# A change to a kernel

A Trainium2 kernel in raw Bass for eight cores. Each change is traced through the code before it is run; then its result is given, and at the end why.

## The inputs

From the reference program:

~~~python
kernel_name = 'mk_seq_preln_d1_jaxref_1024_f81518'
def setup_inputs(seed: int = 0):
    np.random.seed(seed)
    _w = jnp.asarray
    def _L0_attn_setup():
        import jax, jax.numpy as jnp
        import numpy as np
        EPS = 1e-08
        key = jax.random.key(seed)
        k0, k1, k2, k3 = jax.random.split(key, 4)
        B, S, D = (8, 2048, 1024)
        scale = 1.0 / np.sqrt(D)
        x = jax.random.normal(k0, (B, S, D), dtype=jnp.float32)
        Wq = jax.random.normal(k1, (D, D), dtype=jnp.float32) * scale
        Wk = jax.random.normal(k2, (D, D), dtype=jnp.float32) * scale
        Wv = jax.random.normal(k3, (D, D), dtype=jnp.float32) * scale
        return {'x': x, 'Wq': Wq, 'Wk': Wk, 'Wv': Wv}
    _L0_attn_in = _L0_attn_setup()
    def _L0_ffn_setup():
        import jax, jax.numpy as jnp
        import numpy as np
        BLOCK = 16
        _GRID = jnp.array([0.0, 0.5, 1.0, 1.5, 2.0, 3.0, 4.0, 6.0], dtype=jnp.float32)
        _MID = jnp.array([0.25, 0.75, 1.25, 1.75, 2.5, 3.5, 5.0], dtype=jnp.float32)
        def fp4_quant_dequant(x):
            shape = x.shape
            xb = x.reshape(shape[:-1] + (shape[-1] // BLOCK, BLOCK))
            scale = jnp.max(jnp.abs(xb), axis=-1, keepdims=True) / 6.0
            scale = jnp.maximum(scale, jnp.float32(1e-12))
            xn = xb / scale
            idx = jnp.searchsorted(_MID, jnp.abs(xn))
            q = _GRID[idx] * jnp.sign(xn) * scale
            return q.reshape(shape)
        def fp4_linear(x, w):
            xq = fp4_quant_dequant(x)
            wq = fp4_quant_dequant(w)
            return jnp.einsum('bsk,nk->bsn', xq, wq)
        key = jax.random.key(seed)
        k1, k2, k3, k4 = jax.random.split(key, 4)
        H, I = (1024, 2816)
        x = jax.random.normal(k1, (4, 4096, H), dtype=jnp.float32)
        w_gate = jax.random.normal(k2, (I, H), dtype=jnp.float32) * 0.02
        w_up = jax.random.normal(k3, (I, H), dtype=jnp.float32) * 0.02
        w_down = jax.random.normal(k4, (H, I), dtype=jnp.float32) * 0.02
        return {'x': x, 'w_gate': w_gate, 'w_up': w_up, 'w_down': w_down}
    _L0_ffn_in = _L0_ffn_setup()
    _d = {
        "L0_attn_x": _L0_attn_in["x"],
        "L0_attn_Wq": _L0_attn_in["Wq"],
        "L0_attn_Wk": _L0_attn_in["Wk"],
        "L0_attn_Wv": _L0_attn_in["Wv"],
        "L0_ffn_w_gate": _L0_ffn_in["w_gate"],
        "L0_ffn_w_up": _L0_ffn_in["w_up"],
        "L0_ffn_w_down": _L0_ffn_in["w_down"],
    }
    _x0 = _d["L0_attn_x"]
    _d["L0_attn_x"] = jax.random.normal(jax.random.fold_in(jax.random.key(seed), 1), (32, 2048, 1024), dtype=_x0.dtype)
    del _x0
    return _d
~~~

## The kernel

This version passes the check below. Parts that the changes do not touch are left out, as marked.

~~~python
import numpy as np
import ml_dtypes
import contextlib
import concourse.bass as bass
import concourse.mybir as mybir
from concourse.bass_utils import run_bass_kernel_spmd
dt = mybir.dt
F32, F16, I16 = dt.float32, dt.float16, dt.int16
ALU = mybir.AluOpType
ACT = mybir.ActivationFunctionType
AX = mybir.AxisListType
D = 1024
DFF = 2816
NCORES = 8
_c = np.float64(np.pi) / 512.0
PI_HI = float(np.float32(_c))
PI_LO = float(np.float32(_c - np.float64(np.float32(_c))))
SCALE_UP = 16384.0
ACT_CONSTS = [1e-8]
INV_N2 = 2.0 / 1024.0
_CONST_CACHE = {}
def host_consts():
    if _CONST_CACHE:
        return _CONST_CACHE
    e = np.arange(512, dtype=np.int64)
    f = np.concatenate([np.arange(0, 512, 2), np.arange(1, 512, 2)]).astype(np.int64)
    fc = np.concatenate([f, [512]])
    mc = ((256 - np.outer(e, fc) + 512) % 1024) - 512
    ms = ((-np.outer(e, f[1:]) + 512) % 1024) - 512
    mc[mc == -512] = 0
    ms[ms == -512] = 0
    MF = np.concatenate([mc, ms], axis=1).astype(np.int16)
    t = np.arange(128)
    U = ((t[:, None] <= t[None, :]) * (2.0 / 1024.0)).astype(np.float16)
    _CONST_CACHE.update(MF=MF, U=U, IDENT=np.eye(128, dtype=np.float16))
    return _CONST_CACHE
def build(nb, seq):
    NT = nb * (seq // 128)
    NCH = seq // 128
    rows = nb * seq
    nc = bass.Bass("TRN2", target_bir_lowering=False)
    h_x = nc.dram_tensor("x", [rows, D], F32, kind="ExternalInput").ap()
    h_wq = nc.dram_tensor("wq", [D, D], F32, kind="ExternalInput").ap()
    h_wk = nc.dram_tensor("wk", [D, D], F32, kind="ExternalInput").ap()
    h_wv = nc.dram_tensor("wv", [D, D], F32, kind="ExternalInput").ap()
    h_wg = nc.dram_tensor("wg", [DFF, D], F32, kind="ExternalInput").ap()
    h_wu = nc.dram_tensor("wu", [DFF, D], F32, kind="ExternalInput").ap()
    h_wd = nc.dram_tensor("wd", [D, DFF], F32, kind="ExternalInput").ap()
    h_mf = nc.dram_tensor("mf", [D // 2, D], I16, kind="ExternalInput").ap()
    h_u = nc.dram_tensor("u", [128, 128], F16, kind="ExternalInput").ap()
    h_id = nc.dram_tensor("ident", [128, 128], F16, kind="ExternalInput").ap()
    h_out = nc.dram_tensor("out", [rows, D], F32, kind="ExternalOutput").ap()
    h_x2 = nc.dram_tensor("x2spill", [rows, D], F32, kind="Internal").ap()
    h_wuT = nc.dram_tensor("wuT", [128, 8 * DFF], F16, kind="Internal").ap()
    h_wdT = nc.dram_tensor("wdT", [128, 22 * D], F16, kind="Internal").ap()
    es = contextlib.ExitStack()
    SB = lambda n, s, d=F32: es.enter_context(nc.sbuf_tensor(n, s, d))
    SEM = lambda n: es.enter_context(nc.semaphore(n))
    cpool = SB("cpool", [128, len(ACT_CONSTS)])
    for i, v in enumerate(ACT_CONSTS):
        nc.const_aps.register(F32, v, cpool[:, i:i + 1])
    u16 = SB("u16", [128, 128], F16)
    r16 = SB("r16", [128, 128], F16)
    id16 = SB("id16", [128, 128], F16)
    mhalf = SB("mhalf", [128, 1])
    NXA = 7
    NQ = 2
    lsum = [SB(f"lsum_{r}", [128, 1]) for r in range(2)]
    lneg = [SB(f"lneg_{r}", [128, 1]) for r in range(2)]
    lsq = [SB(f"lsq_{r}", [128, 1]) for r in range(2)]
    vtmp = SB("vtmp", [128, 1])
    rsn = SB("rsn", [128, 1])
    nmn = SB("nmn", [128, NXA])
    rp1 = SB("rp1", [128, NXA])
    qbm = SB("qbm", [128, 64])
    qinv = SB("qinv", [128, 64])
    qsd = [SB(f"qsd_{r}", [128, 64]) for r in range(2)]
    st2 = [SB(f"st2_{r}", [128, 12]) for r in range(2)]
    mv2 = [SB(f"mv2_{r}", [128, 2]) for r in range(2)]
    ve2 = [SB(f"ve2_{r}", [128, 1]) for r in range(2)]
    rs2 = [SB(f"rs2_{r}", [128, 1]) for r in range(2)]
    nm2 = [SB(f"nm2_{r}", [128, 1]) for r in range(2)]
    xbm = SB("xbm", [128, 64])
    xsd = SB("xsd", [128, 64])
    xiv = SB("xiv", [128, 64])
    hbm, hsd, hiv = qbm, qsd[0], qinv
    P0, P1, PSD = [es.enter_context(nc.psum_tensor(n, [128, D], F32)) for n in ("ps0", "ps1", "psd")]
    PST = [es.enter_context(nc.psum_tensor(f"pst{i}", [128, D], F16)) for i in range(2)]
    with contextlib.ExitStack() as scope1:
        S1 = lambda n, s, d=F32: scope1.enter_context(nc.sbuf_tensor(n, s, d))
        F16b = S1("f16b", [128, 4 * D], F16)
        We = [S1("we_0", [128, 4 * D], F16)]
        Wo = [S1("wo_0", [128, 4 * D], F16)]
        wf = [S1(f"wf_{i}", [128, 2, D]) for i in range(2)]
        qnp = S1("qnp", [128, D], F16)
    WgT = SB("wgT", [128, 8 * DFF], F16)
    with contextlib.ExitStack() as scopeA:
        SA = lambda n, s, d=F32: scopeA.enter_context(nc.sbuf_tensor(n, s, d))
        G16 = {k: SA(f"g16_{k}", [128, 8 * D], F16) for k in "kqv"}
        A16 = SA("a16", [128, 8 * 512], F16)
        with contextlib.ExitStack() as scopeW:
            wf.append(scopeW.enter_context(nc.sbuf_tensor("wf_2", [128, 2, D], F32)))
        x_last = SA(f"x_{NXA - 1}", [128, D])
        xpad = SA("xpad", [128, D])
        x_sb = [SA(f"x_{i}", [128, D]) for i in range(NXA - 1)] + [x_last]
        xln = [SA(f"xln_{r}", [128, D], F16) for r in range(2)]
        xlnT = [SA(f"xlnT_{r}", [128, 8, 128], F16) for r in range(2)]
        fkq = [SA(f"fkq_{r}", [128, 2, D], F16) for r in range(2)]
        qraw = [SA(f"qraw_{i}", [128, D]) for i in range(2)]
        qn = SA("qn", [128, D], F16)
        q16 = [SA(f"q16_{i}", [128, D], F16) for i in range(2)]
        qT = [SA(f"qT_{i}", [128, 8, 128], F16) for i in range(2)]
        with contextlib.ExitStack() as scopeP:
            SP_ = lambda n, s, d=F32: scopeP.enter_context(nc.sbuf_tensor(n, s, d))
# ... lines 115 to 126 left out
        wT = [SA(f"wT_{r}", [128, 8, 128], F16) for r in range(2)]
    SB2 = SB
    WuT = SB2("wuT_sb", [128, 8 * DFF], F16)
    WdT = SB2("wdT_sb", [128, 22 * D], F16)
    NX = 5
    xr = [SB2(f"xr_{i}", [128, D]) for i in range(1, NX)]
    xr = [SB2("xr_0", [128, D])] + xr
    xf = SB2("xf", [128, D])
    xn = SB2("xn", [128, D], F16)
    xq = [SB2(f"xq_{r}", [128, D], F16) for r in range(2)]
    xqT = [SB2(f"xqT_{r}", [128, 8, 128], F16) for r in range(2)]
    sil = [SB2(f"sil_{i}", [128, 512]) for i in range(3)]
    hf = [SB2(f"hf_{m}", [128, 1024]) for m in range(3)]
    hn = SB2("hn", [128, 1024], F16)
    hq = [SB2(f"hq_{m}", [128, 1024], F16) for m in range(2)]
    hqT = [SB2(f"hqT_{r}", [128, 22, 128], F16) for r in range(2)]
    JCH = [(o, min(512, DFF - o)) for o in range(0, DFF, 512)]
    SEC = [(0, 1024), (1024, 1024), (2048, 768)]
    NJ = len(JCH)
    jobs = [("u", i, 0, D) for i in range(22)] + [("g", i, 0, D) for i in range(22)]
    for i in range(8):
        for off in range(0, DFF, D):
            jobs.append(("d", i, off, min(D, DFF - off)))
    NW = len(jobs)
    h_wsrc = {"g": h_wg, "u": h_wu, "d": h_wd}
    NQST = [sum(1 for j in range(r, NW, 2) if jobs[j][0] != "g") for r in range(2)]
    NPRE = 8
    def jobs_of(i):
        if i < 0:
            return list(range(NPRE))
        if i <= 1:
            return [NPRE, NPRE + 1] if i == 1 else []
        return [NPRE + i] if NPRE + i < NW else []
    PRO = NT - 3
    assert NW - NPRE <= PRO - 1
    s_const, s_u, s_ang, s_sin = map(SEM, ("const", "u", "ang", "sin"))
    s_mf = [SEM(f"mf{i}") for i in range(4)]
    s_wf = [SEM(f"wf{i}") for i in range(3)]
    s_we, s_wo, s_gpe, s_g, s_r16 = map(SEM, ("we", "wo", "gpe", "g", "r16"))
    s_id, s_tr, s_te = map(SEM, ("idl", "tr", "te"))
    s_a = SEM("a")
    s_x = [SEM(f"xld{i}") for i in range(NXA)]
    s_st = [SEM(f"st{i}") for i in range(NXA)]
    s_ls, s_ln, s_lq, s_rs, s_xln = map(SEM, ("ls", "ln", "lq", "rs", "xln"))
    s_k, s_q, s_v, s_cu, s_cr, s_inv = map(SEM, ("k", "q", "v", "cu", "cr", "inv"))
    s_ek, s_eq, s_ev, s_sq, s_ua, s_ch = map(SEM, ("ek", "eq", "ev", "sq", "ua", "ch"))
    s_un, s_z, s_w, s_x2 = map(SEM, ("un", "z", "w", "x2"))
    s_qld = [SEM("qld0"), SEM("qld1")]
    s_qz = SEM("qz")
    s_qs = SEM("qs")
    s_qst = [SEM("qst0"), SEM("qst1")]
    s_wu = [SEM(f"wu{j}") for j in range(NJ)]
    s_wd = [SEM(f"wd{m}") for m in range(3)]
    s_xr = [SEM(f"xr{i}") for i in range(NX)]
    s_bn2, s_rs2, s_xf = map(SEM, ("bn2", "rs2", "xf"))
    s_xqz = SEM("xqz")
    s_gu, s_sil, s_h, s_hqz = map(SEM, ("gu", "sil", "h", "hqz"))
    s_dn, s_res = map(SEM, ("dn", "res"))
    s_out = [SEM(f"out{i}") for i in range(NX)]
    def b3(ap):
        return ap.rearrange("p (b k) -> p b k", k=16)
    def bc(ap, n):
        return ap.unsqueeze(2).broadcast_to((128, n, 16))
    def by_half(ap):
        return ap.rearrange("p (h g f) -> p g h f", h=2, g=2)
    def PSG(n):
        return (P0, P1, PSD)[n % 3]
    def jobs_k(i):
        return {0: [2, 3], 1: [5]}.get(i, [])
    def jobs_q(i):
        return {0: [4], 1: [6]}.get(i, [])
    def jobs_v(i):
        return {1: [7]}.get(i, []) + (jobs_of(i - 1) if i >= 1 else [])
    def flips():
        yield from (("a", ec) for ec in range(4))
        yield from (("j", j) for j in range(2))
        yield from (("x", t) for t in range(2))
        for i in range(NT):
            yield from (("j", j) for j in jobs_k(i))
            if i >= 2:
                yield ("w", i - 2)
            yield from (("j", j) for j in jobs_q(i))
            if 1 <= i and i + 1 < NT:
                yield ("x", i + 1)
            yield from (("j", j) for j in jobs_v(i))
            if i == NT - 1:
                yield ("fx", 0)
# ... lines 214 to 225 left out
    TN = {key: n for n, key in enumerate(flips())}
    def made(key):
        return TN[key] + 1
    def flip(pe, key, src, nblk):
        n = TN[key]
        if n >= 2:
            pe.wait_ge(s_te, n - 1)
        for b in range(nblk):
            mm = pe.transpose(PST[n % 2][:, b * 128:(b + 1) * 128],
                              src[:, b * 128:(b + 1) * 128], id16[:])
        mm.then_inc(s_tr, 1)
    def unflip(s, key, dst, nblk):
        n = TN[key]
        s.wait_ge(s_tr, n + 1)
        s.copy(dst, PST[n % 2][:, 0:nblk * 128].rearrange("p (k n) -> p k n", k=nblk)).then_inc(s_te, 1)
    QZ, QM = 6, 4
    def qnb(j):
        return qnp if j < NPRE and j % 2 == 1 else qn
    def nst(j, r):
        return sum(1 for i in range(r, j, 2) if jobs[i][0] != "g")
    def quant_a(v, src, bm, sd, iv, dst, w, sem, base):
        nbk = w // 16
        v.tensor_reduce(bm[:, 0:nbk], b3(src), AX.X, ALU.max,
                        apply_absolute_value=True).then_inc(sem, 1)
        v.wait_ge(sem, base + 1)
        v.tensor_scalar(sd[:, 0:nbk], bm[:, 0:nbk], SCALE_UP / 6.0, SCALE_UP * 1e-12,
                        ALU.mult, ALU.max).then_inc(sem, 1)
        v.wait_ge(sem, base + 2)
        v.reciprocal(iv[:, 0:nbk], sd[:, 0:nbk]).then_inc(sem, 1)
        v.wait_ge(sem, base + 3)
        v.tensor_tensor(b3(dst), b3(src), bc(iv[:, 0:nbk], nbk), ALU.mult).then_inc(sem, 1)
    def quant_bits(v, n16, sem, base):
        bits = n16.bitcast(I16)
        v.wait_ge(sem, base + 4)
        v.tensor_scalar(bits, bits, 255.0, None, ALU.add).then_inc(sem, 1)
        v.wait_ge(sem, base + 5)
        v.tensor_scalar(bits, bits, -512, None, ALU.bitwise_and).then_inc(sem, 1)
    def quant_b(v, n16, sd, dst, w, sem, base):
        nbk = w // 16
        quant_bits(v, n16, sem, base)
        v.wait_ge(sem, base + 6)
        v.tensor_tensor(b3(dst), b3(n16), bc(sd[:, 0:nbk], nbk), ALU.mult).then_inc(sem, 1)
    def row(t):
        return t * 128
    def xrload(sp, t):
        if t >= NX:
            sp.wait_ge(s_out[t % NX], 16 * (t // NX))
        sp.wait_ge(s_st[t % NXA], 16 * (t // NXA + 1))
        sp.dma_start(xr[t % NX][:], h_x2[row(t):row(t) + 128, :]).then_inc(s_xr[t % NX], 16)
    def wu_load(g, j):
        o, w = JCH[j]
        g.dma_start(WuT[:, 8 * o:8 * (o + w)], h_wuT[:, 8 * o:8 * (o + w)]).then_inc(s_wu[j], 16)
    def wd_load(g):
        for m, (o, w) in enumerate(SEC):
            g0, g1 = o // 128, (o + w) // 128
            g.dma_start(WdT[:, g0 * D:g1 * D], h_wdT[:, g0 * D:g1 * D]).then_inc(s_wd[m], 16)
    def ffn_sync(sp):
        sp.wait_ge(s_un, 2 * NT)
        for t in range(3, NT):
            xrload(sp, t)
        for i in range(NX):
            n = len(range(i, NT, NX))
            if n:
                sp.wait_ge(s_out[i], 16 * n)
    def stats2(g, t):
        r = t % 2
        g.wait_ge(s_bn2, 3 * t + 3)
        if t >= 2:
            g.wait_ge(s_xf, t - 1)
        g.tensor_scalar(ve2[r][:], mv2[r][:, 1:2], 1e-5, None, ALU.add).then_inc(s_rs2, 1)
        g.wait_ge(s_rs2, 3 * t + 1)
        g.tensor_tensor(rs2[r][:], ve2[r][:], mhalf[:], ALU.pow).then_inc(s_rs2, 1)
        g.wait_ge(s_rs2, 3 * t + 2)
        g.tensor_scalar(nm2[r][:], mv2[r][:, 0:1], rs2[r][:], -1.0, ALU.mult,
                        ALU.mult).then_inc(s_rs2, 1)
    def xstore(g, t):
        g.wait_ge(s_x2, 3 * t + 3)
        g.dma_start(h_x2[row(t):row(t) + 128, :], x_sb[t % NXA][:]).then_inc(s_st[t % NXA], 16)
    def ffn_gpsimd(g):
        def store(t):
            g.wait_ge(s_res, t + 1)
            g.dma_start(h_out[row(t):row(t) + 128, :], xr[t % NX][:]).then_inc(s_out[t % NX], 16)
        xstore(g, NT - 1)
        g.wait_ge(s_inv, NT)
        for i in range(NXA):
            g.wait_ge(s_st[i], 16 * len(range(i, NT, NXA)))
        wd_load(g)
        for t in range(NT):
            if t >= 2:
                store(t - 2)
            if t + 2 < NT:
                stats2(g, t + 2)
        store(NT - 2)
        store(NT - 1)
    def xnorm(s, t):
        s.wait_ge(s_rs2, 3 * t + 3)
        if t >= 1:
            s.wait_ge(s_xqz, 7 * (t - 1) + 4)
        else:
            s.wait_ge(s_qs, NW)
        s.activation(xf[:], xr[t % NX][:], ACT.Identity, bias=nm2[t % 2][:],
                     scale=rs2[t % 2][:]).then_inc(s_xf, 1)
    def ev_fx(s, t):
        if t >= 2:
            s.wait_ge(s_gu, NJ * (t - 1))
        elif t == 0:
            for r in range(2):
                s.wait_ge(s_qst[r], 16 * NQST[r])
        unflip(s, ("fx", t), xqT[t % 2][:], 8)
    def ev_w(s, t):
        if t >= 2:
            s.wait_ge(s_inv, t - 1)
        unflip(s, ("w", t), wT[t % 2][:], 8)
    def ffn_scalar(s):
        def silu(t, j):
            o, w = JCH[j]
            n = NJ * t + j
            s.wait_ge(s_gu, n + 1)
            if n >= 3:
                s.wait_ge(s_h, n - 2)
            elif n >= 1:
                s.wait_ge(s_z, 4 * NT - 2)
            s.activation(sil[n % 3][:, 0:w], PSF(n)[:, 0:w], ACT.Silu).then_inc(s_sil, 1)
        def ev_h(t, m):
            o, w = SEC[m]
            if t >= 2:
                s.wait_ge(s_dn, t - 1)
            unflip(s, ("fh", t, m), hqT[t % 2][:, o // 128:(o + w) // 128, :], w // 128)
# ... lines 354 to 385 left out
    def xstats(v, t):
        r = t % 2
        v.wait_ge(s_xr[t % NX], 16 * (t // NX + 1))
        if t >= 2:
            v.wait_ge(s_rs2, 3 * (t - 1))
        v.bn_stats(st2[r][:, 0:6], xr[t % NX][:, 0:512]).then_inc(s_bn2, 1)
        v.bn_stats(st2[r][:, 6:12], xr[t % NX][:, 512:1024]).then_inc(s_bn2, 1)
        v.wait_ge(s_bn2, 3 * t + 2)
        v.bn_aggr(mv2[r][:], st2[r][:]).then_inc(s_bn2, 1)
    def xquant_a(v, t):
        v.wait_ge(s_xf, t + 1)
        if t >= 1:
            v.wait_ge(s_xqz, 7 * t)
        quant_a(v, xf[:], xbm, xsd, xiv, xn[:], D, s_xqz, 7 * t)
    def xquant_b(v, t):
        if t >= 2:
            v.wait_ge(s_tr, made(("fx", t - 2)))
        elif t == 0:
            v.wait_ge(s_te, made(("j", NW - 1)))
        quant_b(v, xn[:], xsd, xq[t % 2][:], D, s_xqz, 7 * t)
    def inv_dst(t):
        return P0 if t == NT - 2 else P1
    def x2(v, t):
        i = t % NXA
        ev, od = inv_dst(t)[:, 0:512], inv_dst(t)[:, 512:1024]
        x = x_sb[i]
        x3 = x[:].rearrange("p (h n) -> p h n", h=2)
        v.wait_ge(s_inv, t + 1)
        v.wait_ge(s_xln, t + 1)
        v.wait_ge(s_rs, 4 * t + 4)
        v.scalar_tensor_tensor(x3, x3, rp1[:, i:i + 1],
                               ev.unsqueeze(1).broadcast_to((128, 2, 512)), ALU.mult,
                               ALU.add).then_inc(s_x2, 1)
        v.wait_ge(s_x2, 3 * t + 1)
        v.scalar_tensor_tensor(x[:, 0:512], x[:, 0:512], nmn[:, i:i + 1], od, ALU.add,
                               ALU.add).then_inc(s_x2, 1)
        v.scalar_tensor_tensor(x[:, 512:1024], x[:, 512:1024], nmn[:, i:i + 1], od, ALU.add,
                               ALU.subtract).then_inc(s_x2, 1)
    def hmul(v, t, j):
        o, w = JCH[j]
        n = NJ * t + j
        m = j // 2
        v.wait_ge(s_sil, n + 1)
        if t >= 1:
            v.wait_ge(s_hqz, 7 * (3 * (t - 1) + m) + 4)
        v.tensor_tensor(hf[m][:, o - 1024 * m:o - 1024 * m + w], sil[n % 3][:, 0:w],
                        PSF(n)[:, 512:512 + w], ALU.mult).then_inc(s_h, 1)
    def ffn_vector(v):
        def hquant_a(t, m):
            o, w = SEC[m]
            n = 3 * t + m
            v.wait_ge(s_h, NJ * t + 2 * m + 2)
            if n >= 1:
                v.wait_ge(s_hqz, 7 * n)
            quant_a(v, hf[m][:, 0:w], hbm, hsd, hiv, hn[:, 0:w], w, s_hqz, 7 * n)
        def hquant_b(t, m):
            o, w = SEC[m]
            n = 3 * t + m
            if n >= 2:
                t2, m2 = divmod(n - 2, 3)
                v.wait_ge(s_tr, made(("fh", t2, m2)))
            quant_b(v, hn[:, 0:w], hsd, hq[n % 2][:, 0:w], w, s_hqz, 7 * n)
        def tail(t):
            v.wait_ge(s_dn, t + 1)
            v.tensor_tensor(xr[t % NX][:], xr[t % NX][:], PSN(t)[:], ALU.add).then_inc(s_res, 1)
        hquant_a(0, 0)
        x2(v, NT - 1)
# ... lines 453 to 486 left out
    def PSU(u):
        return (P0, PSD, P1)[u % 3]
    def PSF(n):
        t, j = divmod(n, NJ)
        return (P0, P1, PSD, P0, PSD, P1)[j] if t == 0 else PSU(7 * (t - 1) + j)
    def PSN(t):
        return PSU(7 * t + 6) if t < NT - 1 else PSU(7 * (NT - 1))
    def pair_free(pe, u):
        t, j = divmod(u - 3, 7)
        if u < 3:
            pe.wait_ge(s_h, 4 + u)
        elif j < 6:
            pe.wait_ge(s_h, NJ * (t + 1) + j + 1)
        else:
            pe.wait_ge(s_res, t + 1)
    def gu(pe, t, j):
# ... lines 503 to 505 left out
        if j == 0:
            pe.wait_ge(s_te, made(("fx", t)))
        if t == 0:
            pe.wait_ge(s_wu[j], 16)
# ... lines 510 to 527 left out
    def ffn_tensor(pe):
        def down(t):
            r = t % 2
            pe.wait_ge(s_te, made(("fh", t, 2)))
            if t == 0:
                for m in range(3):
# ... lines 534 to 541 left out
        def fx(t):
            pe.wait_ge(s_xqz, 7 * t + 7)
            flip(pe, ("fx", t), xq[t % 2], 8)
        def fh(t, m):
            n = 3 * t + m
            pe.wait_ge(s_hqz, 7 * n + 7)
            flip(pe, ("fh", t, m), hq[n % 2], SEC[m][1] // 128)
# ... lines 549 to 573 left out
    def sync(sp):
        def xload(t):
            i = t % NXA
            if t >= NXA:
                sp.wait_ge(s_st[i], 16 * (t // NXA))
            sp.dma_start(x_sb[i][:], h_x[row(t):row(t) + 128, :]).then_inc(s_x[i], 16)
        def qload(j):
            m, i, off, wid = jobs[j]
            if j >= 2:
                sp.wait_ge(s_qz, QZ * (j - 2) + QM)
            sp.dma_start(qraw[j % 2][:, 0:wid],
                         h_wsrc[m][i * 128:(i + 1) * 128, off:off + wid]).then_inc(s_qld[j % 2], 16)
        def qstore(j):
            m, i, off, wid = jobs[j]
            r = j % 2
            if m == "g":
                return
            sp.wait_ge(s_te, made(("j", j)))
            if m == "u":
                o, w = JCH[i * 128 // 512]
# ... lines 594 to 602 left out
        def wload(i):
            ki, c = divmod(i, 4)
            if i >= 3:
                sp.wait_ge(s_wo, i - 2)
            src = (h_wk, h_wq, h_wv)[ki].rearrange("(h e) d -> e h d", h=2)
            sp.dma_start(wf[i % 3][:], src[c * 128:(c + 1) * 128, :, :]).then_inc(s_wf[i % 3], 16)
# ... lines 609 to 619 left out
        xload(3)
        qload(4)
        qload(5)
        qstore(0)
        qload(6)
        qstore(1)
        qload(7)
        for j in range(2, 5):
            qstore(j)
        prev = []
        for i in range(NT + 1):
            if 1 <= i and i + 3 < NT:
                xload(i + 3)
            if i == 0:
                qload(NPRE)
                qstore(5)
                qload(NPRE + 1)
                qstore(6)
            if i == 1:
                qstore(7)
            cur = jobs_of(i)
            for j in prev:
                qstore(j)
            if i == PRO - 1:
                for r in range(2):
                    sp.wait_ge(s_qst[r], 16 * NQST[r])
                xrload(sp, 0)
            if i == NT - 1:
                sp.wait_ge(s_tr, made(("x", NT - 1)))
                xrload(sp, 1)
            if i == NT:
                sp.wait_ge(s_v, NT)
                xrload(sp, 2)
            for j in cur:
                if j + 2 < NW:
                    qload(j + 2)
            prev = cur
        ffn_sync(sp)
    def gpsimd(g):
        for i, cv in enumerate(ACT_CONSTS):
            g.memset(cpool[:, i:i + 1], cv).then_inc(s_const, 1)
        g.memset(mhalf[:], -0.5).then_inc(s_const, 1)
        g.wait_ge(s_const, len(ACT_CONSTS) + 1)
        def ln_mean(t):
            r = t % 2
            g.wait_ge(s_ls, t + 1)
            if t >= 2:
                g.wait_ge(s_rs, 4 * (t - 1))
            g.tensor_scalar(lneg[r][:], lsum[r][:], -1.0 / D, None, ALU.mult).then_inc(s_ln, 1)
        def ln_scale(t):
            i = t % NXA
            r = t % 2
            g.wait_ge(s_lq, t + 1)
            if t >= 1:
                g.wait_ge(s_xln, t)
                g.wait_ge(s_rs, 4 * t)
            g.tensor_scalar(vtmp[:], lsq[r][:], 1.0 / D, 1e-5, ALU.mult, ALU.add).then_inc(s_rs, 1)
            g.wait_ge(s_rs, 4 * t + 1)
            g.tensor_tensor(rsn[:], vtmp[:], mhalf[:], ALU.pow).then_inc(s_rs, 1)
            g.wait_ge(s_rs, 4 * t + 2)
            g.wait_ge(s_ln, t + 1)
            g.tensor_tensor(nmn[:, i:i + 1], lneg[r][:], rsn[:], ALU.mult).then_inc(s_rs, 1)
            g.tensor_scalar(rp1[:, i:i + 1], rsn[:], 1.0, None, ALU.add).then_inc(s_rs, 1)
        def usum(t):
            g.wait_ge(s_sq, t + 1)
            g.tensor_tensor(uu[:, :, 1:512], uu[:, :, 1:512], uu[:, :, 513:1024],
                            ALU.add).then_inc(s_ua, 1)
        def wq_scale(j):
            m, i, off, wid = jobs[j]
            nbk = wid // 16
            g.wait_ge(s_qz, QZ * j + QZ)
            if j >= 2:
                g.wait_ge(s_tr, made(("j", j - 2)))
            g.tensor_tensor(b3(q16[j % 2][:, 0:wid]), b3(qnb(j)[:, 0:wid]),
                            bc(qsd[j % 2][:, 0:nbk], nbk), ALU.mult).then_inc(s_qs, 1)
        def normx(t):
            g.wait_ge(s_rs, 4 * t + 3)
            g.tensor_scalar(xln[t % 2][:], x_sb[t % NXA][:], rsn[:],
                            nmn[:, t % NXA:t % NXA + 1], ALU.mult, ALU.add).then_inc(s_xln, 1)
        for t in range(2):
            ln_mean(t)
            ln_scale(t)
            normx(t)
        for j in range(5):
            wq_scale(j)
        for i in range(NT + 2):
            if i >= 3:
                xstore(g, i - 3)
            if i + 2 < NT:
                ln_mean(i + 2)
            if i == NT - 1:
                stats2(g, 1)
                g.wait_ge(s_k, NT)
                wu_load(g, 0)
                wu_load(g, 1)
                g.wait_ge(s_q, NT)
                wu_load(g, 2)
                wu_load(g, 3)
            if i < NT:
                usum(i)
            if i + 2 < NT:
                ln_scale(i + 2)
                normx(i + 2)
            if i == 0:
                for j in range(5, NPRE):
                    wq_scale(j)
            for j in jobs_of(i):
                wq_scale(j)
            if i == PRO:
                stats2(g, 0)
            if i == NT:
                g.wait_ge(s_v, NT)
                wu_load(g, 4)
                wu_load(g, 5)
        ffn_gpsimd(g)
    def scalar(s):
        def lnsum(t):
            r = t % 2
            s.wait_ge(s_x[t % NXA], 16 * (t // NXA + 1))
            if t >= 2:
                s.wait_ge(s_tr, made(("x", t - 2)))
                s.wait_ge(s_ln, t - 1)
            s.activation(xln[r][:], x_sb[t % NXA][:], ACT.Identity,
                         accum_out=lsum[r][:]).then_inc(s_ls, 1)
        def lnsq(t):
            r = t % 2
            s.wait_ge(s_ln, t + 1)
            s.wait_ge(s_ls, t + 1)
            if t >= 2:
                s.wait_ge(s_rs, 4 * (t - 1))
            s.activation(xln[r][:], x_sb[t % NXA][:], ACT.Square, bias=lneg[r][:],
                         accum_out=lsq[r][:]).then_inc(s_lq, 1)
        def evac_g(n):
            s.wait_ge(s_gpe, n + 1)
            kn, dc = "kqv"[n // 8], n % 8
            s.copy(by_half(G16[kn][:, dc * D:(dc + 1) * D]),
                   PSG(n)[:].rearrange("p (g h f) -> p g h f", g=2, h=2)).then_inc(s_g, 1)
        def ev_j(j):
            m, i, off, wid = jobs[j]
            r = j % 2
            if m == "g":
                dst = WgT[:].rearrange("p (k n) -> p k n", k=8)[:, :, i * 128:(i + 1) * 128]
            else:
                if nst(j, r) > 0:
                    s.wait_ge(s_qst[r], 16 * nst(j, r))
                dst = qT[r][:, 0:wid // 128, :]
            unflip(s, ("j", j), dst, wid // 128)
        for ec in range(4):
            s.dma_start(mfs[ec][:], h_mf[ec * 128:(ec + 1) * 128, :]).then_inc(s_mf[ec], 16)
        s.wait_ge(s_const, len(ACT_CONSTS) + 1)
        for ec in range(4):
            s.wait_ge(s_ang, 2 * ec + 2)
            s.activation(F16b[:, ec * D:(ec + 1) * D], angb[ec % 2][:], ACT.Sin).then_inc(s_sin, 1)
        for n in range(24):
            evac_g(n)
            if n == 19:
                ev_j(0)
            if n == 21:
                ev_j(1)
            if n == 11:
                lnsum(0)
            if n == 12:
                lnsq(0)
            if n == 13:
                lnsum(1)
            if n == 14:
                lnsq(1)
            if n == 7:
                for ec in range(4):
                    unflip(s, ("a", ec), A16[:].rearrange("p (k n) -> p k n", k=8)
                           [:, :, ec * 128:(ec + 1) * 128], 8)
        s.wait_ge(s_g, 24)
        def ev_x(t):
            if t >= 2:
                s.wait_ge(s_v, t - 1)
            unflip(s, ("x", t), xlnT[t % 2][:], 8)
        ev_x(0)
        ev_x(1)
        for i in range(NT):
            r = i % 2
            s.wait_ge(s_k, i + 1)
            if i >= 2:
                s.wait_ge(s_un, 2 * (i - 1))
            s.copy(fkq[r][:, 0, :], P0[:]).then_inc(s_ek, 1)
            for j in jobs_k(i):
                ev_j(j)
            if i >= 2:
                ev_w(s, i - 2)
            if i + 2 < NT:
                lnsum(i + 2)
            if i == NT - 1:
                xnorm(s, 1)
            s.wait_ge(s_q, i + 1)
            s.copy(fkq[r][:, 1, :], P1[:]).then_inc(s_eq, 1)
            for j in jobs_q(i):
                ev_j(j)
            if 1 <= i and i + 1 < NT:
                ev_x(i + 1)
            s.wait_ge(s_ek, i + 1)
            s.wait_ge(s_eq, i + 1)
            if i >= 1:
                s.wait_ge(s_ch, 4 * i)
            s.activation(uu[:], fkq[r][:], ACT.Square).then_inc(s_sq, 1)
            if i + 2 < NT:
                lnsq(i + 2)
            s.wait_ge(s_v, i + 1)
            if i >= 2:
                s.wait_ge(s_z, 4 * (i - 1))
            s.copy(fv[r][:], P0[:]).then_inc(s_ev, 1)
            if i == NT - 1:
                ev_fx(s, 0)
            u = uu[:, :, 0:513]
            s.wait_ge(s_ua, i + 1)
            s.activation(u, u, ACT.Ln).then_inc(s_ch, 1)
            s.wait_ge(s_ch, 4 * i + 1)
            s.activation(u, u, ACT.Exp, scale=0.5).then_inc(s_ch, 1)
            s.wait_ge(s_ch, 4 * i + 2)
            s.activation(u, u, ACT.Ln, bias=1e-8, scale=1.0).then_inc(s_ch, 1)
            s.wait_ge(s_ch, 4 * i + 3)
            if i >= 1:
                s.wait_ge(s_un, 2 * i)
            s.activation(nn[:, :, 0:513], u, ACT.Exp, scale=-1.0).then_inc(s_ch, 1)
            for j in jobs_v(i):
                ev_j(j)
            if i == PRO:
                xnorm(s, 0)
        ffn_scalar(s)
    def vector(v):
        def wfold(i):
            ki, c = divmod(i, 4)
            r = ki % 2
            v.wait_ge(s_wf[i % 3], 16 * (i // 3 + 1))
            if ki == 2:
                v.wait_ge(s_gpe, 8)
            v.tensor_tensor(We[r][:, c * D:(c + 1) * D], wf[i % 3][:, 0, :], wf[i % 3][:, 1, :],
                            ALU.add).then_inc(s_we, 1)
            v.tensor_tensor(Wo[r][:, c * D:(c + 1) * D], wf[i % 3][:, 0, :], wf[i % 3][:, 1, :],
                            ALU.subtract).then_inc(s_wo, 1)
        v.wait_ge(s_u, 16)
        v.tensor_scalar(r16[:], u16[:], -1.0, INV_N2, ALU.mult, ALU.add).then_inc(s_r16, 1)
        for ec in range(4):
            r = ec % 2
            v.wait_ge(s_mf[ec], 16)
            if ec >= 2:
                v.wait_ge(s_sin, ec - 1)
            v.tensor_scalar(angb[r][:], mfs[ec][:], PI_HI, None, ALU.mult).then_inc(s_ang, 1)
            v.wait_ge(s_ang, 2 * ec + 1)
            v.scalar_tensor_tensor(angb[r][:], mfs[ec][:], PI_LO, angb[r][:], ALU.mult,
                                   ALU.add).then_inc(s_ang, 1)
            wfold(ec)
        def wq_a(j):
            m, i, off, wid = jobs[j]
            nbk = wid // 16
            src, sd, iv, dst = qraw[j % 2][:, 0:wid], qsd[j % 2], qinv, qnb(j)[:, 0:wid]
            v.wait_ge(s_qld[j % 2], 16 * (j // 2 + 1))
            if j >= 1:
                v.wait_ge(s_qz, QZ * j)
            if j >= NPRE:
                v.wait_ge(s_qs, j)
            elif j >= 2:
                v.wait_ge(s_qs, j - 1)
            v.tensor_reduce(qbm[:, 0:nbk], b3(src), AX.X, ALU.max,
                            apply_absolute_value=True).then_inc(s_qz, 1)
            v.wait_ge(s_qz, QZ * j + 1)
            v.tensor_scalar(sd[:, 0:nbk], qbm[:, 0:nbk], SCALE_UP / 6.0, SCALE_UP * 1e-12,
                            ALU.mult, ALU.max).then_inc(s_qz, 1)
            v.wait_ge(s_qz, QZ * j + 2)
            v.reciprocal(iv[:, 0:nbk], sd[:, 0:nbk]).then_inc(s_qz, 1)
            v.wait_ge(s_qz, QZ * j + 3)
            v.tensor_tensor(b3(dst), b3(src), bc(iv[:, 0:nbk], nbk), ALU.mult).then_inc(s_qz, 1)
        def wq_b(j):
            m, i, off, wid = jobs[j]
            bits = qnb(j)[:, 0:wid].bitcast(I16)
            v.wait_ge(s_qz, QZ * j + QM)
            v.tensor_scalar(bits, bits, 255.0, None, ALU.add).then_inc(s_qz, 1)
            v.wait_ge(s_qz, QZ * j + QM + 1)
            v.tensor_scalar(bits, bits, -512, None, ALU.bitwise_and).then_inc(s_qz, 1)
        for i in range(4, 12):
            wfold(i)
        v.wait_ge(s_te, made(("a", 3)))
        A3 = A16[:].rearrange("p (k n) -> p k n", k=8)
        v.tensor_scalar(A3[0:1, 0:8:4, :], A3[0:1, 0:8:4, :], 0.5, None, ALU.mult).then_inc(s_a, 1)
        for j in range(NPRE):
            wq_a(j)
            wq_b(j)
        def unit(t):
            r = t % 2
            v.wait_ge(s_ch, 4 * t + 4)
            if t >= 2:
                v.wait_ge(s_w, 4 * (t - 1))
            v.tensor_tensor(kq[r][:, :, 0:513], fkq[r][:, :, 0:513], nn[:, :, 0:513],
                            ALU.mult).then_inc(s_un, 1)
            v.tensor_tensor(kq[r][:, :, 513:1024], fkq[r][:, :, 513:1024], nn[:, :, 1:512],
                            ALU.mult).then_inc(s_un, 1)
        def half2(ap):
            return ap.rearrange("p (h f) -> p h f", h=2)
        def zmul(t):
            r = t % 2
            k_, f_, z_ = kq[r][:, 0, :], fv[r][:], z_s[r]
            v.wait_ge(s_ev, t + 1)
            v.wait_ge(s_un, 2 * t + 2)
            if t >= 1:
                v.wait_ge(s_z, 4 * t)
            if t >= 2:
                if (t - 2) % NCH == NCH - 1:
                    v.wait_ge(s_cu, t - 1)
                else:
                    v.wait_ge(s_cr, (t - 2) - (t - 2) // NCH + 1)
            v.tensor_tensor(z_[:], k_, f_, ALU.mult).then_inc(s_z, 1)
            v.tensor_tensor(half2(zx[:]), half2(k_), half2(f_)[:, ::-1, :], ALU.mult).then_inc(s_z, 1)
            v.wait_ge(s_z, 4 * t + 1)
            v.tensor_tensor(z_[:, 1:512], z_[:, 1:512], z_[:, 513:1024], ALU.subtract).then_inc(s_z, 1)
            v.wait_ge(s_z, 4 * t + 3)
            v.tensor_tensor(z_[:, 513:1024], zx[:, 1:512], zx[:, 513:1024], ALU.add).then_inc(s_z, 1)
        def wmul(t):
            r = t % 2
            q_, w_ = kq[r][:, 1, :], w_s[r]
            v.wait_ge(s_cu, t + 1)
            if t >= 1:
                v.wait_ge(s_w, 4 * t)
            if t >= 2:
                v.wait_ge(s_tr, made(("w", t - 2)))
            v.tensor_tensor(w_[:], PSD[:], q_, ALU.mult).then_inc(s_w, 1)
            v.tensor_tensor(half2(wx[:]), half2(PSD[:])[:, ::-1, :], half2(q_), ALU.mult).then_inc(s_w, 1)
            v.wait_ge(s_w, 4 * t + 1)
            v.tensor_tensor(w_[:, 1:512], w_[:, 1:512], w_[:, 513:1024], ALU.add).then_inc(s_w, 1)
            v.wait_ge(s_w, 4 * t + 3)
            v.tensor_tensor(w_[:, 513:1024], wx[:, 1:512], wx[:, 513:1024],
                            ALU.subtract).then_inc(s_w, 1)
        for i in range(NT):
            if i >= 1:
                unit(i - 1)
                zmul(i - 1)
            for j in jobs_of(i):
                wq_a(j)
                wq_b(j)
            if i == PRO + 1:
                xquant_a(v, 0)
            if i == NT - 1:
                xquant_a(v, 1)
            if i >= 1:
                wmul(i - 1)
            if i >= 2:
                x2(v, i - 2)
            if i == PRO:
                xstats(v, 0)
            if i == PRO + 1:
                xquant_b(v, 0)
                xstats(v, 1)
        unit(NT - 1)
        zmul(NT - 1)
        hmul(v, 0, 0)
        wmul(NT - 1)
        hmul(v, 0, 1)
        x2(v, NT - 2)
        hmul(v, 0, 2)
        xquant_b(v, 1)
        ffn_vector(v)
    def tensor(pe):
        def fold(ki, c, dc, dst):
            we, wo = We[ki % 2], Wo[ki % 2]
            table = by_half(F16b[:, c * D:(c + 1) * D])
            pe.matmul(dst[:, 0:512], we[:, c * D + dc * 128:c * D + (dc + 1) * 128],
                      table[:, 0], start=(c == 0), stop=(c == 3))
            return pe.matmul(dst[:, 512:1024], wo[:, c * D + dc * 128:c * D + (dc + 1) * 128],
                             table[:, 1], start=(c == 0), stop=(c == 3))
        def fj(j):
            pe.wait_ge(s_qs, j + 1)
            flip(pe, ("j", j), q16[j % 2], jobs[j][3] // 128)
        for ki in range(2):
            for dc in range(8):
                n = 8 * ki + dc
                if n >= 3:
                    pe.wait_ge(s_g, n - 2)
                for c in range(4):
                    if dc == 0:
                        pe.wait_ge(s_wo, 4 * ki + c + 1)
                        if ki == 0:
                            pe.wait_ge(s_sin, c + 1)
                    mm = fold(ki, c, dc, PSG(n))
# ... lines 1000 to 1022 left out
        def fx_row(t):
            pe.wait_ge(s_xln, t + 1)
            flip(pe, ("x", t), xln[t % 2], 8)
        def fw(t):
            pe.wait_ge(s_w, 4 * t + 4)
            flip(pe, ("w", t), w_s[t % 2], 8)
        def proj(t, kn, dst, sem):
            r = t % 2
            for kk in range(8):
                for hh in range(2):
                    mm = pe.matmul(
                        dst[:, hh * 512:(hh + 1) * 512], xlnT[r][:, kk, :],
                        G16[kn][:, kk * D + hh * 512: kk * D + (hh + 1) * 512],
                        start=(kk == 0), stop=(kk == 7))
            mm.then_inc(sem, 1)
# ... lines 1038 to 1050 left out
        def cum(t):
            c = t % NCH
            r = t % 2
            pe.wait_ge(s_z, 4 * t + 4)
            if c == 0 and t >= 1:
                pe.wait_ge(s_w, 4 * t - 2)
            for hh in range(2):
                mm = pe.matmul(PSD[:, hh * 512:(hh + 1) * 512], u16[:],
                               z_s[r][:, hh * 512:(hh + 1) * 512],
                               start=(c == 0), stop=True, skip_group_check=True)
            mm.then_inc(s_cu, 1)
        def carry(t):
            c = t % NCH
            r = t % 2
            if c == NCH - 1:
                return
            pe.wait_ge(s_w, 4 * t + 2)
            for hh in range(2):
                mm = pe.matmul(PSD[:, hh * 512:(hh + 1) * 512], r16[:],
                               z_s[r][:, hh * 512:(hh + 1) * 512],
                               start=False, stop=True, skip_group_check=True)
            mm.then_inc(s_cr, 1)
        def inverse(t):
            r = t % 2
            pe.wait_ge(s_te, made(("w", t)))
            dst = inv_dst(t)
            for hh, blocks in enumerate(((0, 1, 4, 5), (2, 3, 6, 7))):
                for kk in blocks:
                    mm = pe.matmul(dst[:, hh * 512:(hh + 1) * 512], wT[r][:, kk, :],
                                   A16[:, kk * 512:(kk + 1) * 512],
                                   start=(kk == blocks[0]), stop=(kk == blocks[3]))
            mm.then_inc(s_inv, 1)
# ... lines 1083 to 1087 left out
        for i in range(NT):
            pe.wait_ge(s_te, made(("x", i)))
            if i >= 1:
                pe.wait_ge(s_ev, i)
# ... lines 1092 to 1098 left out
            for j in jobs_q(i):
                fj(j)
            if 1 <= i and i + 1 < NT:
                fx_row(i + 1)
            pe.wait_ge(s_ek, i + 1)
# ... lines 1104 to 1136 left out
def kernel(L0_attn_x, L0_attn_Wq, L0_attn_Wk, L0_attn_Wv,
           L0_ffn_w_gate, L0_ffn_w_up, L0_ffn_w_down):
    x = np.ascontiguousarray(np.asarray(L0_attn_x, dtype=np.float32))
    B, S, _ = x.shape
# ... lines 1141 to 1163 left out
~~~

## The check

Each version is built for the chip and then run in the instruction-level simulator with its race detector on. The run must end, and the outputs must be finite and agree with the reference within bounds. A version can fail by a data race, a semaphore race, a deadlock, NaN or inf, wrong values, a read of memory that it has not written, or a refusal by the build. The simulator fills memory that was never written with NaN and refuses most reads of bytes that still belong to an earlier tile.

## Change 1, to the kernel above

~~~diff
--- before.py
+++ after.py
@@ -65,9 +65,8 @@
     mhalf = SB("mhalf", [128, 1])
     NXA = 7
     NQ = 2
-    lsum = [SB(f"lsum_{r}", [128, 1]) for r in range(2)]
-    lneg = [SB(f"lneg_{r}", [128, 1]) for r in range(2)]
-    lsq = [SB(f"lsq_{r}", [128, 1]) for r in range(2)]
+    stats = SB("stats", [128, 12])
+    mv = SB("mv", [128, 2])
     vtmp = SB("vtmp", [128, 1])
     rsn = SB("rsn", [128, 1])
     nmn = SB("nmn", [128, NXA])
@@ -167,7 +166,7 @@
     s_a = SEM("a")
     s_x = [SEM(f"xld{i}") for i in range(NXA)]
     s_st = [SEM(f"st{i}") for i in range(NXA)]
-    s_ls, s_ln, s_lq, s_rs, s_xln = map(SEM, ("ls", "ln", "lq", "rs", "xln"))
+    s_bn, s_rs, s_xln = map(SEM, ("bn", "rs", "xln"))
     s_k, s_q, s_v, s_cu, s_cr, s_inv = map(SEM, ("k", "q", "v", "cu", "cr", "inv"))
     s_ek, s_eq, s_ev, s_sq, s_ua, s_ch = map(SEM, ("ek", "eq", "ev", "sq", "ua", "ch"))
     s_un, s_z, s_w, s_x2 = map(SEM, ("un", "z", "w", "x2"))
@@ -660,25 +659,18 @@
             g.memset(cpool[:, i:i + 1], cv).then_inc(s_const, 1)
         g.memset(mhalf[:], -0.5).then_inc(s_const, 1)
         g.wait_ge(s_const, len(ACT_CONSTS) + 1)
-        def ln_mean(t):
-            r = t % 2
-            g.wait_ge(s_ls, t + 1)
-            if t >= 2:
-                g.wait_ge(s_rs, 4 * (t - 1))
-            g.tensor_scalar(lneg[r][:], lsum[r][:], -1.0 / D, None, ALU.mult).then_inc(s_ln, 1)
         def ln_scale(t):
             i = t % NXA
-            r = t % 2
-            g.wait_ge(s_lq, t + 1)
+            g.wait_ge(s_bn, 3 * t + 3)
             if t >= 1:
                 g.wait_ge(s_xln, t)
                 g.wait_ge(s_rs, 4 * t)
-            g.tensor_scalar(vtmp[:], lsq[r][:], 1.0 / D, 1e-5, ALU.mult, ALU.add).then_inc(s_rs, 1)
+            g.tensor_scalar(vtmp[:], mv[:, 1:2], 1e-5, None, ALU.add).then_inc(s_rs, 1)
             g.wait_ge(s_rs, 4 * t + 1)
             g.tensor_tensor(rsn[:], vtmp[:], mhalf[:], ALU.pow).then_inc(s_rs, 1)
             g.wait_ge(s_rs, 4 * t + 2)
-            g.wait_ge(s_ln, t + 1)
-            g.tensor_tensor(nmn[:, i:i + 1], lneg[r][:], rsn[:], ALU.mult).then_inc(s_rs, 1)
+            g.tensor_scalar(nmn[:, i:i + 1], mv[:, 0:1], rsn[:], -1.0, ALU.mult,
+                            ALU.mult).then_inc(s_rs, 1)
             g.tensor_scalar(rp1[:, i:i + 1], rsn[:], 1.0, None, ALU.add).then_inc(s_rs, 1)
         def usum(t):
             g.wait_ge(s_sq, t + 1)
@@ -694,10 +686,11 @@
                             bc(qsd[j % 2][:, 0:nbk], nbk), ALU.mult).then_inc(s_qs, 1)
         def normx(t):
             g.wait_ge(s_rs, 4 * t + 3)
+            if t >= 2:
+                g.wait_ge(s_tr, made(("x", t - 2)))
             g.tensor_scalar(xln[t % 2][:], x_sb[t % NXA][:], rsn[:],
                             nmn[:, t % NXA:t % NXA + 1], ALU.mult, ALU.add).then_inc(s_xln, 1)
         for t in range(2):
-            ln_mean(t)
             ln_scale(t)
             normx(t)
         for j in range(5):
@@ -705,8 +698,6 @@
         for i in range(NT + 2):
             if i >= 3:
                 xstore(g, i - 3)
-            if i + 2 < NT:
-                ln_mean(i + 2)
             if i == NT - 1:
                 stats2(g, 1)
                 g.wait_ge(s_k, NT)
@@ -733,22 +724,6 @@
                 wu_load(g, 5)
         ffn_gpsimd(g)
     def scalar(s):
-        def lnsum(t):
-            r = t % 2
-            s.wait_ge(s_x[t % NXA], 16 * (t // NXA + 1))
-            if t >= 2:
-                s.wait_ge(s_tr, made(("x", t - 2)))
-                s.wait_ge(s_ln, t - 1)
-            s.activation(xln[r][:], x_sb[t % NXA][:], ACT.Identity,
-                         accum_out=lsum[r][:]).then_inc(s_ls, 1)
-        def lnsq(t):
-            r = t % 2
-            s.wait_ge(s_ln, t + 1)
-            s.wait_ge(s_ls, t + 1)
-            if t >= 2:
-                s.wait_ge(s_rs, 4 * (t - 1))
-            s.activation(xln[r][:], x_sb[t % NXA][:], ACT.Square, bias=lneg[r][:],
-                         accum_out=lsq[r][:]).then_inc(s_lq, 1)
         def evac_g(n):
             s.wait_ge(s_gpe, n + 1)
             kn, dc = "kqv"[n // 8], n % 8
@@ -776,14 +751,6 @@
                 ev_j(0)
             if n == 21:
                 ev_j(1)
-            if n == 11:
-                lnsum(0)
-            if n == 12:
-                lnsq(0)
-            if n == 13:
-                lnsum(1)
-            if n == 14:
-                lnsq(1)
             if n == 7:
                 for ec in range(4):
                     unflip(s, ("a", ec), A16[:].rearrange("p (k n) -> p k n", k=8)
@@ -805,8 +772,6 @@
                 ev_j(j)
             if i >= 2:
                 ev_w(s, i - 2)
-            if i + 2 < NT:
-                lnsum(i + 2)
             if i == NT - 1:
                 xnorm(s, 1)
             s.wait_ge(s_q, i + 1)
@@ -820,8 +785,6 @@
             if i >= 1:
                 s.wait_ge(s_ch, 4 * i)
             s.activation(uu[:], fkq[r][:], ACT.Square).then_inc(s_sq, 1)
-            if i + 2 < NT:
-                lnsq(i + 2)
             s.wait_ge(s_v, i + 1)
             if i >= 2:
                 s.wait_ge(s_z, 4 * (i - 1))
@@ -894,14 +857,29 @@
             v.tensor_scalar(bits, bits, 255.0, None, ALU.add).then_inc(s_qz, 1)
             v.wait_ge(s_qz, QZ * j + QM + 1)
             v.tensor_scalar(bits, bits, -512, None, ALU.bitwise_and).then_inc(s_qz, 1)
+        def lnstat(t):
+            i = t % NXA
+            v.wait_ge(s_x[i], 16 * (t // NXA + 1))
+            if t >= 1:
+                v.wait_ge(s_rs, 4 * t)
+            v.bn_stats(stats[:, 0:6], x_sb[i][:, 0:512]).then_inc(s_bn, 1)
+            v.bn_stats(stats[:, 6:12], x_sb[i][:, 512:1024]).then_inc(s_bn, 1)
+            v.wait_ge(s_bn, 3 * t + 2)
+            v.bn_aggr(mv[:], stats[:]).then_inc(s_bn, 1)
         for i in range(4, 12):
             wfold(i)
+            if i == 8:
+                lnstat(0)
+            if i == 10:
+                lnstat(1)
         v.wait_ge(s_te, made(("a", 3)))
         A3 = A16[:].rearrange("p (k n) -> p k n", k=8)
         v.tensor_scalar(A3[0:1, 0:8:4, :], A3[0:1, 0:8:4, :], 0.5, None, ALU.mult).then_inc(s_a, 1)
         for j in range(NPRE):
             wq_a(j)
             wq_b(j)
+            if j == 4:
+                lnstat(2)
         def unit(t):
             r = t % 2
             v.wait_ge(s_ch, 4 * t + 4)
@@ -950,6 +928,8 @@
             if i >= 1:
                 unit(i - 1)
                 zmul(i - 1)
+            if 1 <= i and i + 2 < NT:
+                lnstat(i + 2)
             for j in jobs_of(i):
                 wq_a(j)
                 wq_b(j)
~~~

### Trace

1. Hunks in order.
 - Buffers: `lsum`, `lneg`, `lsq` (six [128,1]) go; single `stats` [128,12] and `mv` [128,2] come.
 - Semaphores: `s_ls`, `s_ln`, `s_lq` become `s_bn`.
 - gpsimd: `ln_mean` goes; `ln_scale` reads `mv` and waits on `s_bn`; `normx` gains a wait on `s_tr`; two `ln_mean` calls go.
 - scalar: `lnsum`, `lnsq` and their prologue and loop calls go.
 - vector: `lnstat` is added, called after `wfold(8)`, after `wfold(10)`, after job 4, and at trip i for token i+2 when 1 <= i < NT-2.

2. Operands. `bn_stats` takes 512 fp32 columns of `x_sb`, writing six columns per half; `bn_aggr` writes `mv`. The kept `xstats` and `stats2` use the same shapes and the same columns: mean at 0:1, variance at 1:2. The mean's two-step scalar form, `mv[:, 0:1], rsn[:], -1.0, ALU.mult, ALU.mult`, gives -mean*rstd, as `lneg*rsn` did. `1e-5` is still added before the power. All operands are in SBUF, so GpSimd may read them; the values agree apart from rounding.

3. Space. Per partition, 24 bytes leave and 48+8 arrive: 32 bytes more. The later phase can be added: three weight tensors 135168, `xr` 20480, `xf` 4096, `xn` 2048, `xq` 4096, `xqT` 4096, `sil` 6144, `hf` 12288, `hn` 2048, `hq` 4096, `hqT` 11264, so 205824. The small tensors were 2792 and become 2824, total 208648. The Trainium skill's SBUF page gives about 208 KiB usable, leaving about 4200 before any padding. The earlier phase includes left-out lines, so its total cannot be formed; growth is 32 bytes before any padding.

4. Do single buffers `stats` and `mv` race? For t=0, `s_bn` goes to 1, 2, then `bn_aggr` after `s_bn, 3*t + 2` makes 3. `ln_scale(0)` waits for 3. `lnstat(1)` waits for `s_rs` 4, which needs all four operations of `ln_scale(0)`, including both reads of `mv`. That chain also includes `bn_aggr(0)`, so `stats` is free. At t=2 the wait is 8 and the counts 7, 8, 9. The last, t=NT-1, waits 4(NT-1). Same-engine reads after writes have explicit waits, as the VectorE page demands.

5. `vtmp` and `rsn`. `ln_scale(t)` waits on `s_xln, t` and `s_rs, 4 * t`, so `normx(t-1)` and the power are finished. `normx(t)` waits for 4t+3, the `nmn` product, while the independent `rp1` operation makes 4t+4. Could `rp1` meet 4t+3 early? The GPSIMD page says each Q7 core takes instructions in order and an instruction completes when all eight cores signal; each core does its share of `nmn` first, so `rp1` cannot complete ahead of it. `x2` waits for 4t+4.

6. Who frees `xln` now? The old guard was `lnsum`'s `s_tr` wait. `normx(t)` now has `g.wait_ge(s_tr, made(("x", t - 2)))`. For t=2 it waits for the transpose of token 0, the previous reader of slot 0. Tokens 0 and 1 have no earlier reader. PE's `fx_row` still waits for `s_xln, t + 1`. At the end, `xr_1` lies at offset 90112 from the start of that region, on `xln`; `xrload(sp, 1)` waits for the transpose of NT-1, which follows every `normx`.

7. `x_sb` reads. `lnstat` waits on `s_x[i]`, 16 for the first use and 32 at t=7. GpSimd gets the load ordering through `s_bn`. A reload waits for the store's `s_st`, the store for `s_x2`, and `x2` for `s_rs` 4t+4, which lies after `lnstat(t)` and before which `normx` is covered by `s_xln`. So slot 0 at t=7 cannot be overwritten while token 0 is read.

8. Does the prologue cycle? `lnstat(0)` follows `wfold(8)`; its load may sit behind `wload(11)`, which needs only `s_wo` 9, already supplied. `lnstat(1)` needs `ln_scale(0)`, which needs only `lnstat(0)`. Sync lines before `xload(3)` are left out, so the place of `xload(0)` and `xload(1)` against `qload(2)` is unseen; `qload(2)` would wait for job 0, after both statistics. Nothing printed puts them behind it.

9. Would `lnstat(2)` be too late? `wq_a(7)` waits for `s_qs` 6, hence `wq_scale(5)`, which GpSimd runs after `ln_scale(2)` in trip 0. Had `lnstat(2)` followed the loop, that would be a cycle. It runs after job 4, needing only `s_rs` 8 from `ln_scale(1)`, before GpSimd's `wq_scale(0)`. Then `ln_scale(2)` goes, `normx(2)` waits for the transpose of x 0, whose order number follows jobs 0 and 1, both scaled earlier. `wq_scale(7)` needs the transpose of job 5 in PE trip 1, which does not need VectorE's trip 1 first.

10. Loop trips. At vector trip i=1, `lnstat(3)` needs `s_rs` 12 from GpSimd trip 0, after `usum(0)`; `unit(0)` already needed that sum. Token 3 is loaded before the sync loop. At i=2, `lnstat(4)` needs `xload(4)`, which sync issues after `qstore(5)` and `qstore(6)`; those need scalar trip 1's k and q parts, ahead of the vector's trip 2. At a middle i, `ln_scale(i+1)` needs `lnstat(i+1)` from trip i-1 and `s_xln` i+1 from `normx(i)`. `xload(i+2)` is in sync trip i-1, behind only jobs of earlier trips. The last, i=NT-3, is token NT-1, before `xstats(v, 0)`; GpSimd then reaches `stats2(g, 0)`. No backward edge appears.

11. Waits removed with the scalar blocks. Their `s_tr`, `s_ln`, `s_rs` and `s_x` waits guarded `xln`, the sums and `x_sb`. The scalar's other accesses retain `s_tr` in `unflip`, `s_un` for `fkq`, `s_ch` for `uu` and `s_z` for `fv`. No printed line still names a removed tensor or semaphore.

12. Weighing. No fault is met in the printed lines. The riskiest access is `normx` overwriting `xln`, closed by its new `s_tr` wait; the riskiest order is `lnstat(2)`, closed by `if j == 4`. The unseen start of `sync` is the main remaining doubt. The forecast is a pass.

Verdict before the run: it passes the check (chance of passing: 87 in 100).

### Result

The version passed the check. It also gave the right result on a Trainium2 chip.

## Why change 1 passed

A near version deadlocked:

~~~text
DeadlockException: Deadlock detected!
simulate(): machine quiescent with 5 timeline(s) still parked — deadlock:
  Core 0: DVE waits for PL, PL waits for DVE.
  Core 0: DVE is stuck at I-6681 (EventSemaphore, just before kernel.py:844): qs (Sem156) is 5 and must be >= 6. PL I-667 (TensorTensor, kernel.py:685) would add 1, but comes 14 instructions after I-653, where PL is stuck; 62 more instructions would add to it.
  Core 0: PL is stuck at I-653 (EventSemaphore, just before kernel.py:668): bn (Sem134) is 6 and must be >= 9. DVE I-6695 (BNStats, kernel.py:865) would add 1, but comes 14 instructions after I-6681, where DVE is stuck; 185 more instructions would add to it.
[cut]
~~~

From that version to this one:

~~~diff
--- before.py
+++ after.py
@@ -879,4 +879,6 @@
             wq_a(j)
             wq_b(j)
+            if j == 4:
+                lnstat(2)
         def unit(t):
             r = t % 2
@@ -927,9 +929,9 @@
                 unit(i - 1)
                 zmul(i - 1)
+            if 1 <= i and i + 2 < NT:
+                lnstat(i + 2)
             for j in jobs_of(i):
                 wq_a(j)
                 wq_b(j)
-            if i + 2 < NT:
-                lnstat(i + 2)
             if i == PRO + 1:
                 xquant_a(v, 0)
~~~

The easiest place to break was the order between job scaling and the third token's statistics. In the prologue `wq_a(7)` waits `v.wait_ge(s_qs, j - 1)`, so for `s_qs` 6. The sixth increment is `wq_scale(5)`, which GpSimd issues in trip 0 only after `ln_scale(2)`. That waits `g.wait_ge(s_bn, 3 * t + 3)`, here 9. `if j == 4: lnstat(2)` supplies the 9 before job 7.

The near version ran `lnstat(2)` in trip 0 of the main loop, after all eight prologue jobs. The message shows it: DVE stuck at I-6681 with `qs` 5 of 6, PL stuck at I-653 with `bn` 6 of 9. I-6695, the first bn_stats that would add, comes after I-6681; I-667, which would add to `qs`, comes after I-653.

A second cycle lay behind it (not run). In trip 1 `wq_a(9)` waits for `s_qs` 9, from `wq_scale(8)`, which follows `ln_scale(3)` and so needs `s_bn` 12. The near version ran `lnstat(3)` after job 9; the passing one runs it before `for j in jobs_of(i)`.

The deciding rule comes from the code and the message: each queue runs its waits in program order, so an increment placed behind a blocked wait cannot arrive until that wait is met; here each of the two waits needed an increment behind the other.

The trace in hindsight. The forecast was right. Step 9 decided it: it found the cycle through `wq_a(7)`, `s_qs` 6 and `ln_scale(2)`, which is the near version's deadlock. One phrase there is false: "needing only `s_rs` 8". `lnstat(2)` also waits `v.wait_ge(s_x[i], 16 * (t // NXA + 1))`, here 16 on `s_x[2]`.

Step 10 left the second edge untested: `wq_a(9)` against `lnstat(3)`, closed by the order before the job loop.

Step 8 rested on the left-out start of `sync`, and said so; the run settles that the early loads do not close a cycle. The pass also settles the space doubt of step 3.

To carry over. When statistics move to an engine that also runs another job stream, list for each wait of that stream the producer's earlier instructions on its queue. Place the statistics ahead of the first wait whose producer sits behind them.
